# A change to a kernel

A Trainium2 kernel in raw Bass. Each change is traced through the code before it is run; then its result is given, and at the end why.

## The inputs

From the reference program:

~~~python
kernel_name = 'mk_adaln_attn_ffn_d4_seqx_r8_e0e7a2'
~~~

The reference program's inputs, by name, type and shape:

~~~text
x: float32 [2, 512, 128]
cond_64: float32 [2, 64]
fside_16xSxS_0: float32 [16, 512, 512]
mask_BxS_bf1: bool [2, 512]
mask_BxS_bk0: bool [2, 512]
L0_cond_g_norm: float32 [128]
L0_cond_Wq: float32 [128, 1024]
L0_cond_Wkv: float32 [128, 128]
L0_cond_q_scale: float32 [64]
L0_cond_k_scale: float32 [64]
L0_cond_null_attn_bias: float32 [16]
L0_cond_w0: float32 [1, 128]
L0_cond_b0: float32 [128]
L0_cond_g0: float32 [128]
L0_cond_w1: float32 [128, 128]
L0_cond_b1: float32 [128]
L0_cond_g1: float32 [128]
L0_cond_w2: float32 [128, 16]
L0_cond_b2: float32 [16]
L0_cond_Wout: float32 [1024, 128]
L0_cond_g_out: float32 [128]
L0_attn_Wq: float32 [128, 128]
L0_attn_Wk: float32 [128, 128]
L0_attn_Wv: float32 [128, 128]
L0_attn_Wo: float32 [128, 128]
L0_attn_rel: float32 [16, 129]
L0_attn_ln_gamma: float32 [128]
L0_attn_ln_beta: float32 [128]
L0_cond2_g_in: float32 [128]
L0_cond2_null_attn_bias: float32 [16]
L0_cond2_Wq: float32 [128, 1024]
L0_cond2_Wkv: float32 [128, 128]
L0_cond2_Wo: float32 [1024, 128]
L0_cond2_g_out: float32 [128]
L0_ffn_gate_weight: float32 [8, 128]
L0_ffn_gate_up_proj: float32 [8, 256, 128]
L0_ffn_down_proj: float32 [8, 128, 128]
L0_ffn_similarity_matrix: float32 [8, 8]
L1_cond_wt: float32 [8, 128]
L1_cond_wg: float32 [8, 64]
L1_cond_w_gate: float32 [8, 128, 64]
L1_cond_w_up: float32 [8, 128, 64]
L1_cond_w_down: float32 [8, 64, 128]
L1_cond_sw_gate: float32 [128, 128]
L1_cond_sw_up: float32 [128, 128]
L1_cond_sw_down: float32 [128, 128]
L1_attn_w_qkv: float32 [128, 384]
L1_attn_proj_matrix: float32 [16, 8, 32]
L1_attn_w_out: float32 [128, 128]
L1_attn_b_out: float32 [128]
L1_cond2_g_in: float32 [128]
L1_cond2_null_attn_bias: float32 [16]
L1_cond2_Wq: float32 [128, 1024]
L1_cond2_Wkv: float32 [128, 128]
L1_cond2_Wo: float32 [1024, 128]
L1_cond2_g_out: float32 [128]
L1_ffn_W1: float32 [128, 512]
L1_ffn_b1: float32 [512]
L1_ffn_quantum_phases: float32 [512]
L1_ffn_quantum_weights_real: float32 [512]
L1_ffn_quantum_weights_imag: float32 [512]
L1_ffn_W2: float32 [512, 128]
L1_ffn_b2: float32 [128]
L2_cond_wt: float32 [8, 128]
L2_cond_wg: float32 [8, 64]
L2_cond_w_gate: float32 [8, 128, 64]
L2_cond_w_up: float32 [8, 128, 64]
L2_cond_w_down: float32 [8, 64, 128]
L2_cond_sw_gate: float32 [128, 128]
L2_cond_sw_up: float32 [128, 128]
L2_cond_sw_down: float32 [128, 128]
L2_attn_Wq: float32 [128, 128]
L2_attn_bq: float32 [128]
L2_attn_Wk: float32 [128, 16]
L2_attn_bk: float32 [16]
L2_attn_Wv: float32 [128, 16]
L2_attn_bv: float32 [16]
L2_attn_Wo: float32 [128, 128]
L2_attn_bo: float32 [128]
L2_cond2_wt: float32 [8, 128]
L2_cond2_wg: float32 [8, 64]
L2_cond2_w_gate: float32 [8, 128, 64]
L2_cond2_w_up: float32 [8, 128, 64]
L2_cond2_w_down: float32 [8, 64, 128]
L2_cond2_sw_gate: float32 [128, 128]
L2_cond2_sw_up: float32 [128, 128]
L2_cond2_sw_down: float32 [128, 128]
L2_ffn_Wr: float32 [8, 128]
L2_ffn_br: float32 [8]
L2_ffn_W1: float32 [8, 512, 128]
L2_ffn_b1: float32 [8, 512]
L2_ffn_W2: float32 [8, 128, 512]
L2_ffn_b2: float32 [8, 128]
L3_cond_wt: float32 [8, 128]
L3_cond_wg: float32 [8, 64]
L3_cond_w_gate: float32 [8, 128, 64]
L3_cond_w_up: float32 [8, 128, 64]
L3_cond_w_down: float32 [8, 64, 128]
L3_cond_sw_gate: float32 [128, 128]
L3_cond_sw_up: float32 [128, 128]
L3_cond_sw_down: float32 [128, 128]
L3_attn_Wq: float32 [4, 128, 128]
L3_attn_Wk: float32 [4, 128, 128]
L3_attn_Wv: float32 [4, 128, 128]
L3_attn_Wo: float32 [4, 128, 128]
L3_attn_bo: float32 [4, 128]
L3_attn_ln1_g: float32 [4, 128]
L3_attn_ln1_b: float32 [4, 128]
L3_attn_W1: float32 [4, 128, 512]
L3_attn_b1: float32 [4, 512]
L3_attn_W2: float32 [4, 512, 128]
L3_attn_b2: float32 [4, 128]
L3_attn_ln2_g: float32 [4, 128]
L3_attn_ln2_b: float32 [4, 128]
L3_cond2_g_norm: float32 [128]
L3_cond2_Wq: float32 [128, 1024]
L3_cond2_Wkv: float32 [128, 128]
L3_cond2_q_scale: float32 [64]
L3_cond2_k_scale: float32 [64]
L3_cond2_null_attn_bias: float32 [16]
L3_cond2_w0: float32 [1, 128]
L3_cond2_b0: float32 [128]
L3_cond2_g0: float32 [128]
L3_cond2_w1: float32 [128, 128]
L3_cond2_b1: float32 [128]
L3_cond2_g1: float32 [128]
L3_cond2_w2: float32 [128, 16]
L3_cond2_b2: float32 [16]
L3_cond2_Wout: float32 [1024, 128]
L3_cond2_g_out: float32 [128]
L3_ffn_router_w: float32 [128, 8]
L3_ffn_router_b: float32 [8]
L3_ffn_w1: float32 [8, 128, 512]
L3_ffn_b1: float32 [8, 512]
L3_ffn_w2: float32 [8, 512, 128]
L3_ffn_b2: float32 [8, 128]
~~~

## The kernel

This version passes the check below. Parts that the changes do not touch are left out, as marked.

~~~python
from contextlib import ExitStack
import concourse.bass as bass
from concourse import mybir
F32 = mybir.dt.float32
BF16 = mybir.dt.bfloat16
I32 = mybir.dt.int32
U8 = mybir.dt.uint8
ALU = mybir.AluOpType
ACT = mybir.ActivationFunctionType
AX = mybir.AxisListType
P = 128
B, N, D = 2, 512, 128
TOK = B * N
NT = TOK // P
TPB = N // P
HEADS = 16
DH = 64
# ... lines 18 to 25 left out
        self.eng, self.sem, self.n = eng, sem, 0
    def __call__(self, ins, wait=True):
# ... lines 28 to 33 left out
class Stage:
# ... lines 35 to 37 left out
    def sb(self, name, shape, dt=F32):
        return self.ctx.enter_context(self.nc.sbuf_tensor(f"{self.name}_{name}", shape, dt))
    def ps(self, name, shape, dt=F32):
        return self.ctx.enter_context(self.nc.psum_tensor(f"{self.name}_{name}", shape, dt))
    def sem(self, name):
        s = self.nc.alloc_semaphore(f"{self.name}_{name}")
        self.sems.append(s)
        return s
# ... lines 46 to 49 left out
    def wait_ahead(self, sp, ahead):
        if ahead:
            sp.wait_ge(self.ahead_in, 16 * len(ahead))
# ... lines 53 to 65 left out
def dram_view(ap, offset, pattern):
    return bass.AP(tensor=ap.tensor, offset=offset, ap=pattern)
# ... lines 68 to 77 left out
def layer_norm(nc, name, src, dst, gain, shift=None, dst_cols=None, ident=None, tiles=NT, silu=False, ahead=()):
    only_cols = dst is None
    with Stage(nc, name) as st:
# ... lines 81 to 95 left out
        def _(sp):
# ... lines 97 to 103 left out
            st.wait_ahead(sp, ahead)
# ... lines 105 to 195 left out
def add_columns(nc, name, cols, rows, ident, add=True):
# ... lines 197 to 215 left out
def shared_kv(nc, name, xn_cols, wkv, null_kv, kT, k_null, v_rows, v_null, ident, k_gain=None, q_gain=None):
    with Stage(nc, name) as st:
# ... lines 218 to 270 left out
        def _(dve):
# ... lines 272 to 277 left out
            link(dve.tensor_copy(v_rows[:, :, :], kv[:, :, DH:2 * DH]), wait=False)
# ... lines 279 to 309 left out
def plain_queries(nc, name, x_cols, w, qT, groups, scale=1.0):
# ... lines 311 to 335 left out
def unit_queries(nc, name, xn_cols, wq, scale, rq, qT, ident):
    W = TPB * HEADS
    with Stage(nc, name) as st:
# ... lines 339 to 345 left out
        q_ready, q_read, sq_ready, sq_read, nrm_ready, root_ready, chain, scaled, turned_ready, t_dve, t_act = (
# ... lines 347 to 350 left out
        def _(pe):
            def turn(t):
                pe.wait_ge(scaled, t + 1)
                if t >= 2:
                    pe.wait_ge(t_dve, t - 1)
                    pe.wait_ge(t_act, t - 1)
# ... lines 357 to 370 left out
        def _(act):
# ... lines 372 to 374 left out
            for t in range(NT):
# ... lines 376 to 379 left out
                act.activation(raw[:, t, :], q[:, t % 2, :], ACT.Copy).then_inc(q_read, 1)
# ... lines 381 to 383 left out
            for t in range(NT):
                act.wait_ge(turned_ready, t + 1)
                act.activation(qT[:, 4:8, t * P:(t + 1) * P], turned[:, t % 2, 1, :].rearrange("p (h q) -> p h q", q=P),
                               ACT.Copy).then_inc(t_act, 1)
        @block.vector
        def _(dve):
# ... lines 390 to 407 left out
            def scale_rows(t):
                x = raw[:, t, :].rearrange("p (h d) -> p h d", h=HEADS)
                dve.wait_ge(q_read, t + 1)
                dve.tensor_tensor(x, x, rq[:, t, :].unsqueeze(2).to_broadcast([P, HEADS, DH]), ALU.mult)\
                    .then_inc(scaled, 1)
            def copy_turned(t):
                dve.wait_ge(turned_ready, t + 1)
                dve.tensor_copy(qT[:, 0:4, t * P:(t + 1) * P],
                                turned[:, t % 2, 0, :].rearrange("p (h q) -> p h q", q=P)).then_inc(t_dve, 1)
# ... lines 417 to 429 left out
            for t in range(TPB, NT):
                scale_rows(t)
                copy_turned(t - 2)
            copy_turned(NT - 2)
            copy_turned(NT - 1)
TILES = (3, 0, 2, 1)
BIG = 3.0e38
class TurnTable:
    def __init__(self, steps):
        self.place, self.engine, self.count, self.freed = {}, {}, {}, []
        self.done = [{"dve": 0, "act": 0}]
        for i in range(steps + TPB):
            if 2 <= i < steps + 2:
# ... lines 443 to 450 stand in the diff
        self.place[block], self.engine[block], self.count[block] = len(self.freed), engine, now[engine]
        self.freed.append((engine, now[engine]))
        self.done.append(now)
    def copied(self, s):
        last = max(self.place[s, qt, heads[0]] for qt in range(TPB) for heads in head_groups(qt))
# ... lines 456 to 462 stand in the diff
    UNITS = PAIRS * B
    STEPS = UNITS * TPB
    turns = TurnTable(STEPS)
    with Stage(nc, name) as st:
        bias = st.sb("bias", [P, 4, TPB, N]) if side is not None else None
        S = st.sb("S", [P, 2, TPB, 2, N + 1])
        PT = st.sb("PT", [P, 2, 2, TPB, N])
# ... lines 470 to 483 stand in the diff
        block = st.block()
        def unit(s):
            return s // B, s % B
        def rows(pair, h):
            first = span * ((2 * pair + h) % per)
            return slice(first, first + span)
        def group(pair):
            return 2 * pair // per
        def step(i):
            return i // TPB, TILES[i % TPB]
# ... lines 494 to 509 stand in the diff
            def causal(pair):
                for h in range(2):
                    pool.wait_ge(bias_in[pair % 2 * 2 + h], 16 * TPB * (pair // 2 + 1))
                    diagonal = bias[:, pair % 2 * 2 + h, :, N - P:N]
                    pool.affine_select(out=diagonal, in_=diagonal, compare_op=ALU.is_ge, fill=NEG, base=0,
                                       pattern=[[0, TPB], [-1, P]], channel_multiplier=1).then_inc(bias_ready, 1)
            def null_column(s):
                pair, b = unit(s)
                if s >= 2:
                    pool.wait_ge(probs, 2 * TPB * (s - 1))
                    pool.wait_ge(weighed, s - 1)
                pool.tensor_copy(S[:, s % 2, :, :, 0], nnull[:, b * TPB:(b + 1) * TPB, 2 * pair:2 * pair + 2])\
# ... lines 522 to 535 stand in the diff
            if null:
# ... lines 537 to 543 stand in the diff
                        null_column(s + 2)
                if side is not None and s % B == B - 1 and s // B + 2 < PAIRS:
                    causal(s // B + 2)
        @block.tensor
        def _(pe):
            def scores(i):
                s, qt = step(i)
                pair, b = unit(s)
                n = (qt + 1) * P
                if i >= 2:
                    pe.wait_ge(negated, 2 * (i - 1))
                if mask is not None:
                    for h in range(2):
                        pe.matmul(psS[:, i % 2 * 2 + h, 0:n], C.sel[rows(pair, h), :],
                                  mask[rows(pair, h), b * N:b * N + n], start=True, stop=False, skip_group_check=True)
                for h in range(2):
                    r = rows(pair, h)
                    keys = kT[r, b * N:b * N + n] if len(kT.shape) == 2 else kT[r, group(pair), b * N:b * N + n]
                    pe.matmul(psS[:, i % 2 * 2 + h, 0:n], qT[r, group(pair), b * N + qt * P:b * N + (qt + 1) * P],
                              keys, start=mask is None, stop=True, skip_group_check=True,
                              tile_position=(r.start, 0)).then_inc(s_out, 1)
            def bank(block):
                n = turns.place[block]
                if n >= 3:
                    engine, count = turns.freed[n - 3]
                    pe.wait_ge(t_in[engine], count)
                return n % 3
            def turn(i):
                s, qt = step(i)
                pe.wait_ge(probs, 2 * i + 2)
                for heads in head_groups(qt):
                    k, col = bank((s, qt, heads[0])), 0
                    for h in heads:
                        for kb in range(qt + 1):
                            last = pe.transpose(psT[:, k, col:col + P], S[:, s % 2, qt, h, 1 + kb * P:1 + (kb + 1) * P],
# ... lines 579 to 590 stand in the diff
                    for engine, count in turns.copied(s).items():
                        pe.wait_ge(t_in[engine], count)
                    if s >= 1:
                        pe.wait_ge(o_in, s)
                for kb in blocks:
                    for h in range(2):
                        r = rows(pair, h)
                        stationary = v[:, b * TPB + kb, :] if len(v.shape) == 3 else v[:, b * TPB + kb, 2 * pair + h, :]
                        last = pe.matmul(psO[r, kb * P:N], stationary, PT[:, s % 2, h, kb, kb * P:N],
                                         start=kb == 0, stop=kb == TPB - 1, skip_group_check=True,
                                         tile_position=(0, r.start))
                if TPB - 1 in blocks:
                    last.then_inc(pv_out, 1)
            for i in range(STEPS + 2 * TPB):
                if i < STEPS:
                    scores(i)
# ... lines 607 to 613 stand in the diff
        @block.scalar
        def _(act):
            def exps(i, h):
                s, qt = step(i)
                if null:
                    act.wait_ge(nulls_in, s + 1)
                act.wait_ge(negated, 2 * i + h + 1)
                x = S[:, s % 2, qt, h, 1 - null:1 + (qt + 1) * P]
                act.activation(x, x, ACT.Exp, bias=nmax[:, s % 2, qt, h:h + 1], scale=-1.0,
                               accum_out=rsum[:, s % 2, qt, h:h + 1]).then_inc(probs, 1)
            def copy_turned(i):
                s, qt = step(i)
                for heads in head_groups(qt):
                    block = s, qt, heads[0]
                    if turns.engine[block] == "act":
                        act.wait_ge(t_out, turns.place[block] + 1)
                        if s >= 2:
                            act.wait_ge(pv_out, s - 1)
                        k, h, m = turns.place[block] % 3, heads[0], len(heads)
# ... lines 633 to 644 stand in the diff
                    exps(i, 0)
                if 2 <= i < STEPS + 2:
# ... lines 647 to 654 stand in the diff
                s, qt = step(i)
                pair, b = unit(s)
                n, head = (qt + 1) * P, 2 * pair + h
                if side is not None:
                    dve.wait_ge(bias_ready, head + 1)
                dve.wait_ge(s_out, 2 * i + h + 1)
                add = toeplitz[:, head, N - n:N] if side is None else bias[:, pair % 2 * 2 + h, qt, N - n:N]
                dve.tensor_tensor_reduce(out=S[:, s % 2, qt, h, 1:1 + n], in0=psS[:, i % 2 * 2 + h, 0:n], in1=add,
                                         scale=-1.0, scalar=nnull[:, b * TPB + qt, head:head + 1] if null else BIG,
                                         op0=ALU.add, op1=ALU.min, accum_out=nmax[:, s % 2, qt, h:h + 1])\
                    .then_inc(negated, 1)
            def copy_turned(i):
                s, qt = step(i)
                for heads in head_groups(qt):
                    block = s, qt, heads[0]
                    if turns.engine[block] == "dve":
                        dve.wait_ge(t_out, turns.place[block] + 1)
                        if s >= 2:
                            dve.wait_ge(pv_out, s - 1)
                        k, h, m = turns.place[block] % 3, heads[0], len(heads)
                        dve.tensor_copy(PT[:, s % 2, h:h + m, 0:qt + 1, qt * P:(qt + 1) * P],
                                        psT[:, k, 0:m * (qt + 1) * P].rearrange("p (h k q) -> p h k q", h=m, q=P))\
                            .then_inc(t_dve, 1)
            def invert(s):
                dve.wait_ge(probs, 2 * TPB * (s + 1))
                dve.reciprocal(rinv[:, s % 2, :, :], rsum[:, s % 2, :, :]).then_inc(inv, 1)
# ... lines 681 to 687 stand in the diff
            for i in range(STEPS + 2 * TPB):
                if i < STEPS:
                    negate(i, 0)
                    negate(i, 1)
                if 2 <= i < STEPS + 2:
                    copy_turned(i - 2)
                if i % TPB == 1 and TPB < i < STEPS + TPB:
                    invert(i // TPB - 1)
                if i % TPB == 2 and i > 2 * TPB:
                    outputs(i // TPB - 2)
def null_scores(nc, name, xn_cols, wq, k_null, bias, nnull, ident, rq=None):
    with Stage(nc, name) as st:
        prod = st.sb("prod", [P, HEADS, DH])
        wn = st.sb("wn", [P, HEADS])
        nb = st.sb("nb", [P, HEADS])
        spread = st.sb("spread", [P, P])
# ... lines 704 to 709 left out
        def _(sp):
            sp.dma_start(nb[:, :], row_to_all(bias, HEADS)).then_inc(loaded, 16)
        @block.tensor
        def _(pe):
            pe.wait_ge(spread_ready, 1)
            pe.matmul(row[:, 0:DH], spread[:, :], ident[:, 0:DH], start=True, stop=True).then_inc(row_ready, 1)
# ... lines 716 to 720 left out
        def _(dve):
            link = Chain(dve, chain)
            dve.tensor_copy(spread[:, :], k_null[:, 0:1].to_broadcast([P, P])).then_inc(spread_ready, 1)
            dve.wait_ge(row_ready, 1)
            link(dve.tensor_tensor(prod[:, :, :], wq[:, :].rearrange("p (h d) -> p h d", h=HEADS), row[:, None, 0:DH].to_broadcast([P, HEADS, DH]),
# ... lines 726 to 729 left out
            if rq is not None:
                link(dve.tensor_tensor(nnull[:, :, :], y[:, :, :], rq[:, :, :], ALU.mult))
            dve.scalar_tensor_tensor(out=nnull[:, :, :], in0=y[:, :, :] if rq is None else nnull[:, :, :], scalar=-1.0,
                                     in1=nb[:, None, :].to_broadcast([P, NT, HEADS]), op0=ALU.mult, op1=ALU.subtract)
def project_heads(nc, name, OT, groups, w, dst, C, addends=(), null=None):
    with Stage(nc, name) as st:
        y = st.ps("y", [P, NT, N])
        y_ready, chain = (st.sem(x) for x in ("y_ready", "chain"))
        if null is not None:
            weight, value = null
            spread = st.sb("spread", [P, groups, HEADS])
            share = st.sb("share", [HEADS, D])
            turned = st.sb("turned", [HEADS, TOK])
            spread_in, share_out, share_in, t_out, t_in = (
                st.sem(x) for x in ("spread_in", "share_out", "share_in", "t_out", "t_in"))
        block = st.block()
        @block.tensor
        def _(pe):
            if null is not None:
# ... lines 749 to 751 left out
                last.then_inc(t_out, 1)
                pe.wait_ge(spread_in, 1)
# ... lines 754 to 775 left out
        def _(act):
            if null is not None:
                act.wait_ge(t_out, 1)
# ... lines 779 to 781 left out
        def _(dve):
            link = Chain(dve, chain)
            if null is not None:
                link(dve.memset(spread[:, :, :], 0.0))
                for c in range(2):
                    rows = slice(c * DH, (c + 1) * DH)
# ... lines 788 to 791 left out
                last.then_inc(spread_in, 1)
# ... lines 793 to 802 left out
def toeplitz_from_table(nc, name, table, scratch, T, C):
    with Stage(nc, name) as st:
        turned = st.sb("turned", [P, HEADS, N])
        ps = st.ps("ps", [P, 4, N])
        stored, flipped, out_v, out_a = (st.sem(x) for x in ("stored", "flipped", "out_v", "out_a"))
        spread = [st.sem(f"spread{h}") for h in range(4)]
        block = st.block()
        @block.sync
        def _(sp):
            sp.dma_start(scratch, table[:, :]).then_inc(stored, 16)
            sp.wait_ge(stored, 16)
            for q in range(4):
                sp.dma_start(turned[:, q * 4:(q + 1) * 4, :],
                             dram_view(scratch, q * 4 * TOEP, [[1, P], [TOEP, 4], [1, N]])).then_inc(spread[q], 16)
        @block.tensor
        def _(pe):
            for h in range(HEADS):
                if h % 4 == 0:
                    pe.wait_ge(spread[h // 4], 16)
# ... lines 822 to 826 left out
        def _(act):
            for h in range(1, HEADS, 2):
                act.wait_ge(flipped, h + 1)
                act.activation(T[:, h, 0:N], ps[:, h % 4, :], ACT.Copy).then_inc(out_a, 1)
        @block.vector
        def _(dve):
            for h in range(0, HEADS, 2):
                dve.wait_ge(flipped, h + 1)
                dve.tensor_copy(T[:, h, 0:N], ps[:, h % 4, :]).then_inc(out_v, 1)
def position_bias(nc, name, I, pre, T, scratch, C):
    ident = C.ident
    h = nc.sbuf_tensor
    with ExitStack() as ctx:
        rows = ctx.enter_context(h(f"{name}_rows", [P, TPB, D], F32))
# ... lines 841 to 888 left out
        with Stage(nc, name + "_out") as st:
# ... lines 890 to 895 left out
            def _(sp):
                sp.dma_start(w2[:, :], I[pre + "w2"]).then_inc(loaded, 16)
                sp.dma_start(b2[:, :], dram_view(I[pre + "b2"], 0, [[1, HEADS], [1, 1]])).then_inc(loaded, 16)
# ... lines 899 to 908 left out
        toeplitz_from_table(nc, name + "_spread", table, scratch, T, C)
def distance_bias(nc, name, rel, T, scratch, C):
    R = rel.shape[1]
    with ExitStack() as ctx:
        table = ctx.enter_context(nc.sbuf_tensor(f"{name}_table", [HEADS, TOEP], F32))
        with Stage(nc, name + "_in") as st:
# ... lines 915 to 921 left out
            def _(dve):
# ... lines 923 to 925 left out
                dve.tensor_copy(table[:, 0:N - R + 1], r[:, 0:1].to_broadcast([HEADS, N - R + 1]))
        toeplitz_from_table(nc, name + "_spread", table, scratch, T, C)
def cosine_attention(nc, name, I, pre, src, dst, C, scratch):
    with ExitStack() as ctx:
        def sb(n, shape, dt=F32):
            return ctx.enter_context(nc.sbuf_tensor(f"{name}_{n}", shape, dt))
        T = sb("T", [P, HEADS, N])
        wo = sb("wo", [P, INNER // P, D])
        kT = sb("kT", [P, TOK])
        k_null = sb("k_null", [P, 2])
        nnull = sb("nnull", [P, NT, HEADS])
        v_rows = sb("v_rows", [P, NT, DH])
        v_null = sb("v_null", [P, 1])
        pnull = sb("pnull", [P, NT, HEADS])
        rq = sb("rq", [P, NT, HEADS])
        qT = sb("qT", [P, HEADS // 2, TOK])
        position_bias(nc, name + "_pos", I, pre, T, scratch, C)
        with ExitStack() as inner:
            wq, wkv, xn_cols = (inner.enter_context(nc.sbuf_tensor(f"{name}_{n}", [P, width], F32))
                                for n, width in (("wq", INNER), ("wkv", 2 * DH), ("xn_cols", TOK)))
            layer_norm(nc, name + "_ln", src, None, I[pre + "g_norm"], dst_cols=xn_cols, ident=C.ident,
                       ahead=((wkv[:, :], I[pre + "Wkv"]), (wq[:, :], I[pre + "Wq"])))
            shared_kv(nc, name + "_kv", xn_cols, wkv, I["cond_64"], kT, k_null, v_rows, v_null, C.ident,
# ... lines 949 to 955 stand in the diff
def biased_attention(nc, name, I, pre, src, dst, dst_cols, C):
    with ExitStack() as ctx:
        def sb(n, shape, dt=F32):
            return ctx.enter_context(nc.sbuf_tensor(f"{name}_{n}", shape, dt))
        wo = sb("wo", [P, INNER // P, D])
        kT = sb("kT", [P, TOK])
        k_null = sb("k_null", [P, 2])
        nnull = sb("nnull", [P, NT, HEADS])
        v_rows = sb("v_rows", [P, NT, DH])
        v_null = sb("v_null", [P, 1])
        pnull = sb("pnull", [P, NT, HEADS])
        qT = sb("qT", [P, HEADS // 2, TOK])
        with ExitStack() as inner:
            wq, wkv, xn_cols = (inner.enter_context(nc.sbuf_tensor(f"{name}_{n}", [P, width], F32))
                                for n, width in (("wq", INNER), ("wkv", 2 * DH), ("xn_cols", TOK)))
            layer_norm(nc, name + "_ln", src, None, I[pre + "g_in"], dst_cols=xn_cols, ident=C.ident,
                       ahead=((wkv[:, :], I[pre + "Wkv"]), (wq[:, :], I[pre + "Wq"])))
# ... lines 973 to 979 stand in the diff
def distance_attention(nc, name, I, pre, src, X, C, scratch):
    HD, ROWS = 8, 32
    GROUPS = HEADS * ROWS // P
    with ExitStack() as ctx:
        def sb(n, shape, dt=F32):
            return ctx.enter_context(nc.sbuf_tensor(f"{name}_{n}", shape, dt))
        T = sb("T", [P, HEADS, N])
        wo = sb("wo", [P, GROUPS, D])
        qT = sb("qT", [P, GROUPS, TOK])
        kT = sb("kT", [P, GROUPS, TOK])
        v_rows = sb("v_rows", [P, NT, HEADS, ROWS])
        distance_bias(nc, name + "_b", I[pre + "rel"], T, scratch, C)
        with ExitStack() as inner:
            w = inner.enter_context(nc.sbuf_tensor(f"{name}_w", [P, 3, D], F32))
            wide = inner.enter_context(nc.sbuf_tensor(f"{name}_wide", [P, 2, HEADS, ROWS], F32))
            xn_cols = inner.enter_context(nc.sbuf_tensor(f"{name}_xn_cols", [P, TOK], F32))
            layer_norm(nc, name + "_ln", src, None, I[pre + "ln_gamma"], I[pre + "ln_beta"], dst_cols=xn_cols,
                       ident=C.ident, ahead=tuple((w[:, n, :], I[pre + x]) for n, x in enumerate(("Wq", "Wk", "Wv"))))
            narrow_heads(nc, name + "_v", I[pre + "Wo"], xn_cols, w, wide, wo, v_rows)
# ... lines 999 to 1005 stand in the diff
    per = P // ROWS
    with Stage(nc, name) as st:
        y = st.ps("y", [P, NT, D])
        cleared, loaded, y_ready = (st.sem(x) for x in ("cleared", "loaded", "y_ready"))
        block = st.block()
        @block.sync
        def _(sp):
            sp.wait_ge(cleared, 3)
            for a in range(per):
                sp.dma_start(wo[a * ROWS:a * ROWS + HD, :, :],
                             w_o.rearrange("(g a d) n -> a d g n", a=per, d=HD)[a, :, :, :]).then_inc(loaded, 16)
            sp.wait_ge(loaded, 16 * per)
        @block.gpsimd
        def _(pool):
            pool.memset(wide[:, :, :, :], 0.0).then_inc(cleared, 1)
            pool.memset(v_rows[:, :, :, :], 0.0).then_inc(cleared, 1)
# ... lines 1022 to 1028 left out
        def _(dve):
# ... lines 1030 to 1034 left out
            dve.tensor_copy(v_rows[:, :, :, 0:HD], y[:, :, :].rearrange("p t (h d) -> p t h d", d=HD))
def first_maximum(link, dve, s, best, onehot, place, C):
    shape = [s.shape[0], s.shape[1], E]
    desc = C.desc[0:shape[0], None, :].to_broadcast(shape)
    link(dve.tensor_reduce(best, s, AX.X, ALU.max))
    link(dve.tensor_tensor(onehot, s, best.unsqueeze(2).to_broadcast(shape), ALU.is_equal))
    link(dve.tensor_tensor(onehot, onehot, desc, ALU.mult))
    link(dve.tensor_reduce(place, onehot, AX.X, ALU.max))
    link(dve.tensor_tensor(onehot, desc, place.unsqueeze(2).to_broadcast(shape), ALU.is_equal))
def route(nc, name, x_cols, w, C, cT, softmax=True, temper=1.0, group=None, bias=None, top=2, norm=None,
          capacity=None, similarity=None, ahead=()):
    with Stage(nc, name) as st:
# ... lines 1047 to 1055 left out
        m1, m2, den, place = (st.sb(x, [P, NT]) for x in ("m1", "m2", "den", "place"))
# ... lines 1057 to 1073 left out
        def _(sp):
# ... lines 1075 to 1078 left out
            if bias is not None:
                sp.dma_start(br[:, :], row_to_all(bias, E)).then_inc(loaded, 16)
# ... lines 1081 to 1083 left out
            st.wait_ahead(sp, ahead)
# ... lines 1085 to 1190 left out
def gated_experts(nc, name, x_cols, wg, wu, wd, sg, chunk, n_chunks, leaky, cT, C, dst):
    per = P // chunk
# ... lines 1193 to 1195 left out
    with Stage(nc, name) as st:
# ... lines 1197 to 1241 left out
        def _(act):
            if not leaky:
                load_table(act, st, ACT.Silu, x_cols[:, 0:1])
            for k in range(len(steps)):
# ... lines 1246 to 1248 left out
                act.activation(gs[:, k % 2, :], psG[:, :], ACT.Copy if leaky else ACT.Silu).then_inc(g_in, 1)
# ... lines 1250 to 1274 left out
def grouped_experts(nc, name, I, pre, x_cols, dst, C):
    units = E * DH
    with ExitStack() as ctx:
        cT, wg, wu, wd, sg = (
            ctx.enter_context(nc.sbuf_tensor(f"{name}_{n}", shape, F32))
            for n, shape in (("cT", [E, TOK]), ("wg", [P, units]), ("wu", [P, units]), ("wd", [P, units // P, D]),
                             ("sg", [P, 3, P])))
        route(nc, name + "_r", x_cols, I[pre + "wt"], C, cT, temper=0.5, group=(I[pre + "wg"], I["cond_64_T"]),
              norm=(ALU.add, 1e-20),
              ahead=((wg[:, :], I[pre + "w_gate"]), (wu[:, :], I[pre + "w_up"]),
# ... lines 1285 to 1287 left out
def rerouted_experts(nc, name, I, pre, x_cols, dst, C):
    units = E * P
    with ExitStack() as ctx:
        cT, wg, wu, wd = (
            ctx.enter_context(nc.sbuf_tensor(f"{name}_{n}", shape, F32))
            for n, shape in (("cT", [E, TOK]), ("wg", [P, units]), ("wu", [P, units]), ("wd", [P, E, D])))
        route(nc, name + "_r", x_cols, I[pre + "gate_weight"], C, cT, norm=(ALU.max, 1e-12),
              similarity=I[pre + "similarity_matrix"],
              ahead=((wg[:, :], I[pre + "gate"]), (wu[:, :], I[pre + "up"]),
                     (wd[:, :, :], I[pre + "down"].rearrange("(c p) n -> p c n", p=P))))
        gated_experts(nc, name + "_x", x_cols, wg, wu, wd, None, P, E, False, cT, C, dst)
def linear_attention(nc, name, I, pre, x_cols, X, C):
    F, HD = 32, 8
    CH = HEADS * F // P
    with ExitStack() as ctx:
        def sb(n, shape, dt=F32):
            return ctx.enter_context(nc.sbuf_tensor(f"{name}_{n}", shape, dt))
        qT = sb("qT", [P, TOK])
        kT = sb("kT", [P, TOK])
# ... lines 1307 to 1437 left out
def columns_out(nc, name, x_cols, w, X, bias, K=1, held=None):
    with Stage(nc, name) as st:
# ... lines 1440 to 1445 left out
        def _(sp):
            if not held:
                sp.dma_start(ws[:, :, :], w.rearrange("(c p) n -> p c n", p=P)).then_inc(loaded, 16)
                sp.dma_start(bs[:, :], row_to_all(bias, D)).then_inc(loaded, 16)
# ... lines 1450 to 1562 left out
def expert_mlps(nc, name, x_cols, w1, b1, w2, b2, func, cT, c_scratch, dst):
    FCH = w1.shape[2] // P
    HALF = FCH * B
    STEPS = 2 * HALF
    with Stage(nc, name) as st:
# ... lines 1568 to 1576 left out
        loaded, stored, h_out, a_out, hid_ready, y_out = (
            st.sem(x) for x in ("loaded", "stored", "h_out", "a_out", "hid_ready", "y_out"))
# ... lines 1579 to 1583 left out
        def _(sp):
            sp.dma_start(c_scratch, cT[:, :]).then_inc(stored, 16)
# ... lines 1586 to 1598 left out
            sp.wait_ge(stored, 16)
# ... lines 1600 to 1634 left out
        def _(act):
            load_table(act, st, func, x_cols[:, 0:1])
            def body(it, first):
                for j in range(STEPS):
# ... lines 1639 to 1644 left out
                    act.activation(a[:, j % 4, :], psH[:, j % 4, :], func,
                                   bias=b1s[:, s, f:f + 1]).then_inc(a_out, 1)
# ... lines 1647 to 1668 left out
def windowed_attention(nc, name, I, pre, x_cols, X, C):
    QT, WIN, HD, KV = 96, 32, 8, 2
# ... lines 1671 to 1673 left out
    PAD = NU * QT + WIN
    with ExitStack() as ctx:
        def sb(n, shape, dt=F32):
            return ctx.enter_context(nc.sbuf_tensor(f"{name}_{n}", shape, dt))
        xp = sb("xp", [P, B, PAD])
        qT = sb("qT", [P, 4, TOK])
        kT = sb("kT", [P, KV, 4, B, PAD])
        vw = sb("vw", [P, B * NU, KV, HD + 1])
        OT = sb("OT", [P, TOK])
        with Stage(nc, name + "_qkv") as st:
# ... lines 1684 to 1702 left out
            def _(sp):
# ... lines 1704 to 1714 left out
                sp.dma_start(bv[:, :], dram_view(I[pre + "bv"], 0, [[KV * HD, 1], [1, KV * HD]])).then_inc(loaded, 16)
# ... lines 1716 to 1735 left out
            def _(act):
                act.wait_ge(loaded, n_loads)
                act.wait_ge(k_clear, 2)
                for k, (g, b) in enumerate(key_jobs):
                    act.wait_ge(k_raw, k + 1)
                    for h in range(4):
                        rows = slice(32 * h, 32 * h + 32)
                        last = act.activation(kT[rows, g, h, b, HALF:HALF + N], pk[rows, k % 2, :], ACT.Identity,
                                              bias=bk[rows, g:g + 1])
                    last.then_inc(k_evac, 1)
            @block.gpsimd
            def _(pool):
                pool.memset(kT[:, 1, :, :, :], 0.0).then_inc(k_clear, 1)
# ... lines 1749 to 1756 left out
            def _(dve):
# ... lines 1758 to 1761 left out
                dve.memset(kT[:, 0, :, :, :], 0.0).then_inc(k_clear, 1)
                dve.memset(vw[:, :, :, HD:HD + 1], 1.0)
                dve.wait_ge(loaded, n_loads)
                for k, (_, _, dst, bias) in enumerate(jobs):
                    dve.wait_ge(raw, k + 1)
                    dve.tensor_scalar(dst, ps[:, k % 4, :], bias, None, ALU.add).then_inc(evac, 1)
# ... lines 1768 to 1770 left out
        with Stage(nc, name + "_at") as st:
# ... lines 1772 to 1776 left out
            rinv = st.sb("rinv", [P, HEADS])
            O = st.sb("O", [P, HEADS, HD])
            psS = st.ps("psS", [P, 4, N])
            psT = st.ps("psT", [P, 2, N])
            psO = st.ps("psO", [P, N])
            psX = st.ps("psX", [P, N])
            made, s_out, maxed, s_in, expd, t_out, t_in, o_out, inv, o_in, ot_out, ot_in = (
                st.sem(x) for x in ("made", "s_out", "maxed", "s_in", "expd", "t_out", "t_in", "o_out", "inv",
# ... lines 1785 to 1796 left out
            def _(pe):
                def scores(k):
# ... lines 1799 to 1807 left out
                    last.then_inc(s_out, 1)
                def turn_group(k, j):
# ... lines 1810 to 1816 left out
                    last.then_inc(t_out, 1)
                def values_group(k, j):
                    b, u, m = units[k]
                    pe.wait_ge(t_in, 4 * k + j + 1)
                    if k and j == 0:
                        pe.wait_ge(o_in, k)
# ... lines 1823 to 1834 left out
                def turn(k):
                    b, u, m = units[k]
                    pe.wait_ge(o_in, k + 1)
# ... lines 1838 to 1849 left out
            def _(act):
                load_table(act, st, ACT.Exp, qT[:, 0, 0:1])
                for k in range(len(units) + 2):
# ... lines 1853 to 1857 left out
                    if 1 <= k <= len(units):
                        b, u, m = units[k - 1]
                        for j in range(4):
                            act.wait_ge(t_out, 4 * (k - 1) + j + 1)
                            if k >= 2 and j == 0:
                                act.wait_ge(o_out, k - 1)
                            act.activation(PT[0:KW, 4 * j:4 * j + 4, 0:m],
                                           psT[0:KW, j % 2, 0:4 * QT].rearrange("p (y q) -> p y q", y=4)[:, :, 0:m],
                                           ACT.Copy).then_inc(t_in, 1)
# ... lines 1867 to 1871 left out
            def _(dve):
                def finish(k):
# ... lines 1874 to 1876 left out
                    dve.reciprocal(rinv[0:m, :], o[:, :, HD]).then_inc(inv, 1)
                    dve.wait_ge(inv, k + 1)
                    if k:
                        dve.wait_ge(ot_out, k)
                    dve.tensor_tensor(O[0:m, :, :], o[:, :, 0:HD],
                                      rinv[0:m, :].unsqueeze(2).to_broadcast([m, HEADS, HD]), ALU.mult)\
                        .then_inc(o_in, 1)
                for k, (b, u, m) in enumerate(units):
                    dve.wait_ge(s_out, k + 1)
# ... lines 1886 to 1891 left out
                    dve.tensor_tensor(S[0:m, :, :].rearrange("p (c r) j -> p c r j", c=4), s,
                                      n4.unsqueeze(3).to_broadcast([m, 4, 4, KW]), ALU.subtract).then_inc(s_in, 1)
# ... lines 1894 to 1897 left out
def layered_attention(nc, name, I, pre, Y, C):
    L, HD, LH, BK = 4, 16, 4, 64
    LW = LH * HD
    NB = N // BK
    FCH = 4
    with ExitStack() as ctx:
        def sb(n, shape, dt=F32):
            return ctx.enter_context(nc.sbuf_tensor(f"{name}_{n}", shape, dt))
# ... lines 1906 to 1942 left out
        with nc.Fori(0, L) as layer:
# ... lines 1944 to 1949 left out
            layer_norm(nc, name + "_ln1", Y, None, row("ln1_g"), row("ln1_b"), dst_cols=xc, ident=C.ident,
                       ahead=((wr[:, 0:D], matrix("Wv")), (wr[:, D:D + LW], matrix("Wq")[:, LW:D]),
# ... lines 1952 to 1954 left out
            with Stage(nc, name + "_qkv") as st:
# ... lines 1956 to 1960 left out
                l_out, r_out, chain, shifted, expd, lowered, low_exp, q_ready, t_out = (
# ... lines 1962 to 1966 left out
                def _(pe):
# ... lines 1968 to 1979 left out
                    last.then_inc(t_out, 1)
                @block.scalar
                def _(act):
# ... lines 1983 to 1992 left out
                    for h in range(LH):
                        rows = slice(32 * h, 32 * h + 32)
                        act.activation(klT[rows, h, :].rearrange("p (b j) -> p b j", b=B), psL[rows, 2:4, :], ACT.Copy)
                @block.vector
                def _(dve):
# ... lines 1998 to 2015 left out
                    dve.wait_ge(t_out, 1)
                    dve.tensor_copy(qgT[:, :], psL[0:LW, 0:2, :])
            with Stage(nc, name + "_glob") as st:
# ... lines 2019 to 2025 left out
                def _(pe):
                    for k in range(B * NB):
                        rows = slice(BK * (k % 2), BK * (k % 2) + BK)
# ... lines 2029 to 2032 left out
                    for k in range(B * NB):
                        rows = slice(BK * (k % 2), BK * (k % 2) + BK)
# ... lines 2035 to 2038 left out
                def _(dve):
# ... lines 2040 to 2051 left out
                    dve.tensor_tensor(ctxs[:, :, :], ctxs[:, :, :],
                                      own[:, None, :].to_broadcast([LW, B * NB, LW]), ALU.mult).then_inc(c_ready, 1)
                    dve.wait_ge(g_out, 1)
                    dve.tensor_copy(O[:, :, LW:D], psG[:, :, :])
            with Stage(nc, name + "_loc") as st:
# ... lines 2057 to 2060 left out
                rinv = st.sb("rinv", [P, LH])
                psS = st.ps("psS", [P, 2, LH, 2 * P])
                psT = st.ps("psT", [P, LH, 2, P])
                psO = st.ps("psO", [P, LH, HD])
                s_out, maxed, expd, t_out, t_in, t_in2, o_out, o_in, inv = (
                    st.sem(x) for x in ("s_out", "maxed", "expd", "t_out", "t_in", "t_in2", "o_out", "o_in", "inv"))
                block = st.block()
                @block.tensor
                def _(pe):
                    def scores(t):
# ... lines 2071 to 2081 left out
                        last.then_inc(s_out, 1)
                    def turn(t):
# ... lines 2084 to 2091 left out
                        last.then_inc(t_out, 1)
                    def values(t):
# ... lines 2094 to 2096 left out
                        if t:
                            pe.wait_ge(o_in, t)
# ... lines 2099 to 2111 left out
                def _(act):
                    load_table(act, st, ACT.Exp, xc[:, 0:1])
                    for t in range(NT + 2):
                        if t >= 2:
                            lo = 0 if (t - 2) % TPB else 1
                            act.wait_ge(t_out, t - 1)
                            if t >= 3:
                                act.wait_ge(o_out, t - 2)
                            act.activation(PT[:, 0:2, lo:2, :], psT[:, 0:2, lo:2, :], ACT.Copy).then_inc(t_in, 1)
                        if t < NT:
                            lo = 0 if t % TPB else P
                            act.wait_ge(maxed, t + 1)
                            for h in range(LH):
                                act.activation(Pm[:, t % 2, h, lo:2 * P], psS[:, t % 2, h, lo:2 * P], ACT.Exp,
                                               bias=nmax[:, t % 2, h:h + 1], accum_out=rsum[:, t % 4, h:h + 1])\
                                    .then_inc(expd, 1)
                @block.vector
                def _(dve):
                    for t in range(NT + 3):
                        if 2 <= t < NT + 2:
                            lo = 0 if (t - 2) % TPB else 1
                            dve.wait_ge(t_out, t - 1)
                            if t >= 3:
                                dve.wait_ge(o_out, t - 2)
                            dve.tensor_copy(PT[:, 2:4, lo:2, :], psT[:, 2:4, lo:2, :]).then_inc(t_in2, 1)
                        if t >= 3:
                            if t >= 4:
                                dve.wait_ge(o_in, t - 3)
                            dve.reciprocal(rinv[:, :], rsum[:, (t - 3) % 4, :]).then_inc(inv, 1)
                            dve.wait_ge(inv, t - 2)
                            dve.wait_ge(o_out, t - 2)
                            dve.tensor_tensor(O[:, t - 3, 0:LW].rearrange("p (h d) -> p h d", h=LH), psO[:, :, :],
                                              rinv[:, :].unsqueeze(2).to_broadcast([P, LH, HD]), ALU.mult)\
                                .then_inc(o_in, 1)
                        if t < NT:
                            lo = 0 if t % TPB else P
                            dve.wait_ge(s_out, t + 1)
# ... lines 2149 to 2154 left out
            layer_norm(nc, name + "_ln2", Y, None, row("ln2_g"), row("ln2_b"), dst_cols=xc, ident=C.ident,
                       ahead=((w1[:, :], matrix("W1")), (b1[:, :], matrix("b1")),
# ... lines 2157 to 2185 left out
class Constants:
    def __init__(self, nc, ctx, I):
        def sb(n, shape, dt=F32):
            return ctx.enter_context(nc.sbuf_tensor(n, shape, dt))
        self.ident = sb("ident", [P, P])
# ... lines 2191 to 2196 left out
        self.mask_bf1 = sb("mask_bf1", [P, TOK], BF16)
        self.mask_bk0 = sb("mask_bk0", [P, TOK], BF16)
        self.sel = sb("sel", [P, P], BF16)
        masks = (("mask_BxS_bf1", self.mask_bf1), ("mask_BxS_bk0", self.mask_bk0))
        with Stage(nc, "consts") as st:
# ... lines 2202 to 2206 left out
            def _(sp):
                for n, (m, _) in enumerate(masks):
                    for p in (0, DH):
                        sp.dma_start(raw[p:p + 1, n, :], dram_view(I[m], 0, [[TOK, 1], [1, TOK]]))\
                            .then_inc(loaded, 16)
            @block.gpsimd
            def _(pool):
                for m, v in ((self.ident, 0.0), (self.identb, 0.0), (self.trib, 0.0), (self.flip, 0.0), (self.ones, 1.0),
                             (self.upto, 1.0), (self.sel, 0.0), (self.mask_bf1, 0.0), (self.mask_bk0, 0.0)):
# ... lines 2216 to 2242 left out
        def _(sp):
            sp.dma_start(X[:, :, :], x.rearrange("(t p) d -> p t d", p=P)).then_inc(loaded, 16)
            sp.wait_ge(loaded, 16)
def store_rows(nc, name, X, out):
    with Stage(nc, name) as st:
        stored = st.sem("stored")
        block = st.block()
        @block.sync
        def _(sp):
            sp.dma_start(out.rearrange("(t p) d -> p t d", p=P), X[:, :, :]).then_inc(stored, 16)
            sp.wait_ge(stored, 16)
def program(nc, I, out):
    Stage.cleared = []
    with ExitStack() as ctx:
# ... lines 2257 to 2262 stand in the diff
        Z = sb("Z", [P, TOK])
        scratch = nc.dram_tensor("bias_table", (HEADS, TOEP), F32, kind="Internal").ap()
        c_scratch = nc.dram_tensor("expert_weights", (E, TOK), F32, kind="Internal").ap()
        load_rows(nc, "load_x", I["x"], X)
        cosine_attention(nc, "l0c", I, "L0_cond_", X, Y, C, scratch)
        distance_attention(nc, "l0a", I, "L0_attn_", Y, X, C, scratch)
        biased_attention(nc, "l0b", I, "L0_cond2_", X, Y, cols, C)
        rerouted_experts(nc, "l0f", I, "L0_ffn_", cols, Z, C)
        add_columns(nc, "l0s", Z, X, C.ident)
        rows_to_columns(nc, "l0t", X, cols, C.ident)
        grouped_experts(nc, "l1c", I, "L1_cond_", cols, Z, C)
        linear_attention(nc, "l1a", I, "L1_attn_", Z, X, C)
        biased_attention(nc, "l1b", I, "L1_cond2_", X, Y, cols, C)
        phase_ffn(nc, "l1f", I, "L1_ffn_", cols, X, C)
# ... lines 2277 to 2281 left out
        with ExitStack() as inner:
            cT = inner.enter_context(nc.sbuf_tensor("l2f_cT", [E, TOK], F32))
            route(nc, "l2f_r", Z, I["L2_ffn_Wr"], C, cT, softmax=False, bias=I["L2_ffn_br"], top=1)
# ... lines 2285 to 2294 left out
        with ExitStack() as inner:
            cT = inner.enter_context(nc.sbuf_tensor("l3f_cT", [E, TOK], F32))
            route(nc, "l3f_r", cols, I["L3_ffn_router_w"], C, cT, bias=I["L3_ffn_router_b"],
# ... lines 2298 to 2302 left out
LAYOUT = {
    "x": lambda a: a.reshape(TOK, D),
    "L0_attn_Wq": lambda a: a.T, "L0_attn_Wk": lambda a: a.T, "L0_attn_Wv": lambda a: a.T,
    "L0_attn_Wo": lambda a: a.T,
    "L0_attn_rel": lambda a: a[:, ::-1],
    "L0_ffn_gate_weight": lambda a: a.T,
# ... lines 2309 to 2340 left out
    arrays, I = {}, {}
# ... lines 2342 to 2346 left out
        I[name] = nc.dram_tensor(f"in_{name}", a.shape, _mybir.dt.from_np(a.dtype), kind="ExternalInput").ap()
# ... lines 2348 to 2351 left out
~~~

## The check

Each version is built for the chip and then run in the instruction-level simulator with its race detector on. The run must end, and the outputs must be finite and agree with the reference within bounds. A version can fail by a data race, a semaphore race, a deadlock, NaN or inf, wrong values, a read of memory that it has not written, or a refusal by the build. The simulator fills memory that was never written with NaN and refuses most reads of bytes that still belong to an earlier tile.

## Change 1, to the kernel above

~~~diff
--- before.py
+++ after.py
@@ -443,8 +443,6 @@
                 s, qt = (i - 2) // TPB, TILES[(i - 2) % TPB]
                 for heads in head_groups(qt):
                     self.add((s, qt, heads[0]), "act" if (qt, heads[0]) in ((3, 1), (0, 0)) else "dve")
-            if i % TPB == 3 and i >= TPB + 3:
-                self.add((i // TPB - 1, "inverse"), "act")
     def add(self, block, engine):
         now = dict(self.done[-1])
         now[engine] += 1
@@ -456,7 +454,7 @@
         return self.done[last + 1]
 def head_groups(qt):
     return ((0, 1),) if qt < 2 else ((0,), (1,))
-def attend(nc, name, qT, kT, v, C, span, mask=None, nnull=None, pnull=None, toeplitz=None, side=None, ahead=()):
+def attend(nc, name, qT, kT, v, C, span, turned_sums, mask=None, nnull=None, pnull=None, toeplitz=None, side=None, ahead=()):
     per = P // span
     null = nnull is not None
     PAIRS = HEADS // 2
@@ -470,14 +468,13 @@
         nmax = st.sb("nmax", [P, 2, TPB, 2])
         rsum = st.sb("rsum", [P, 2, TPB, 2])
         rinv = st.sb("rinv", [P, 2, TPB, 2])
-        spread = st.sb("spread", [P, 2, TPB, P])
         inverse = st.sb("inverse", [P, 2, N])
         psS = st.ps("psS", [P, 4, N])
         psT = st.ps("psT", [P, 3, N])
         psO = st.ps("psO", [P, N])
-        s_out, negated, nulls_in, probs, t_out, t_dve, t_act, inv, spread_in, pv_out, o_in, bias_ready = (
+        s_out, negated, nulls_in, probs, t_out, t_dve, t_act, inv, stored, inverse_in, pv_out, o_in, bias_ready = (
             st.sem(x) for x in ("s_out", "negated", "nulls_in", "probs", "t_out", "t_dve", "t_act", "inv",
-                                "spread_in", "pv_out", "o_in", "bias_ready"))
+                                "stored", "inverse_in", "pv_out", "o_in", "bias_ready"))
         weighed = st.sem("weighed")
         bias_in = [st.sem(f"bias_in{n}") for n in range(4)]
         t_in = {"dve": t_dve, "act": t_act}
@@ -494,16 +491,36 @@
         @block.sync
         def _(sp):
             st.load_ahead(sp, ahead)
+            def load_bias(pair):
+                for h in range(2):
+                    for qt in range(TPB):
+                        n = (qt + 1) * P
+                        sp.dma_start(bias[:, pair % 2 * 2 + h, qt, N - n:N],
+                                     side[2 * pair + h, qt * P:(qt + 1) * P, 0:n])\
+                            .then_inc(bias_in[pair % 2 * 2 + h], 16)
+            def turn_inverse(s):
+                slot = s % 2 * 2 * N
+                sp.wait_ge(inv, s + 1)
+                if s >= 2:
+                    sp.wait_ge(inverse_in, 16 * (s - 1))
+                    sp.wait_ge(o_in, s - 1)
+                for h in range(2):
+                    sp.dma_start(dram_view(turned_sums, slot + h * N, [[1, P], [P, TPB]]), rinv[:, s % 2, :, h],
+                                 allow_slow_non_contiguous=True)\
+                        .then_inc(stored, 16)
+                sp.wait_ge(stored, 32 * (s + 1))
+                pair = unit(s)[0]
+                sp.dma_start(inverse[rows(pair, 0).start:rows(pair, 1).stop, s % 2, :],
+                             dram_view(turned_sums, slot, [[N, 2], [0, span], [1, N]]))\
+                    .then_inc(inverse_in, 16)
             if side is not None:
-                for pair in range(PAIRS):
-                    if pair >= 2:
-                        sp.wait_ge(negated, (pair - 1) * B * TPB * 2)
-                    for h in range(2):
-                        for qt in range(TPB):
-                            n = (qt + 1) * P
-                            sp.dma_start(bias[:, pair % 2 * 2 + h, qt, N - n:N],
-                                         side[2 * pair + h, qt * P:(qt + 1) * P, 0:n])\
-                                .then_inc(bias_in[pair % 2 * 2 + h], 16)
+                load_bias(0)
+                load_bias(1)
+            for s in range(UNITS):
+                turn_inverse(s)
+                if side is not None and s % B == B - 1 and s // B + 2 < PAIRS:
+                    sp.wait_ge(negated, (s + 1) * 2 * TPB)
+                    load_bias(s // B + 2)
             st.wait_ahead(sp, ahead)
         @block.gpsimd
         def _(pool):
@@ -522,14 +539,9 @@
                     .then_inc(nulls_in, 1)
             def null_weight(s):
                 pair, b = unit(s)
+                pool.wait_ge(inv, s + 1)
                 pool.tensor_tensor(pnull[:, b * TPB:(b + 1) * TPB, 2 * pair:2 * pair + 2], S[:, s % 2, :, :, 0],
                                    rinv[:, s % 2, :, :], ALU.mult).then_inc(weighed, 1)
-            def spread_inverse(s):
-                pool.wait_ge(inv, s + 1)
-                if s >= 2:
-                    pool.wait_ge(t_out, turns.place[s - 2, "inverse"] + 1)
-                r = rinv[:, s % 2, :, :].unsqueeze(2).unsqueeze(4).to_broadcast([P, TPB, per // 2, 2, span])
-                pool.tensor_copy(spread[:, s % 2, :, :].rearrange("p t (r h d) -> p t r h d", h=2, d=span), r)                    .then_inc(spread_in, 1)
             if side is not None:
                 causal(0)
                 causal(1)
@@ -537,7 +549,6 @@
                 null_column(0)
                 null_column(1)
             for s in range(UNITS):
-                spread_inverse(s)
                 if null:
                     null_weight(s)
                     if s + 2 < UNITS:
@@ -579,12 +590,6 @@
                                                 C.ident[:, :])
                             col += P
                     last.then_inc(t_out, 1)
-            def turn_inverse(s):
-                pe.wait_ge(spread_in, s + 1)
-                k = bank((s, "inverse"))
-                for qt in range(TPB):
-                    last = pe.transpose(psT[:, k, qt * P:(qt + 1) * P], spread[:, s % 2, qt, :], C.ident[:, :])
-                last.then_inc(t_out, 1)
             def values(s, blocks):
                 pair, b = unit(s)
                 if 0 in blocks:
@@ -607,7 +612,6 @@
                 if 2 <= i < STEPS + 2:
                     turn(i - 2)
                 if i % TPB == 3 and TPB < i < STEPS + TPB:
-                    turn_inverse(i // TPB - 1)
                     values(i // TPB - 1, (0,))
                 if i % TPB == 1 and i > 2 * TPB:
                     values(i // TPB - 2, (1, 2, 3))
@@ -633,12 +637,6 @@
                         act.activation(PT[:, s % 2, h:h + m, 0:qt + 1, qt * P:(qt + 1) * P],
                                        psT[:, k, 0:m * (qt + 1) * P].rearrange("p (h k q) -> p h k q", h=m, q=P),
                                        ACT.Copy).then_inc(t_act, 1)
-            def copy_inverse(s):
-                act.wait_ge(t_out, turns.place[s, "inverse"] + 1)
-                if s >= 2:
-                    act.wait_ge(o_in, s - 1)
-                act.activation(inverse[:, s % 2, :], psT[:, turns.place[s, "inverse"] % 3, :], ACT.Copy)\
-                    .then_inc(t_act, 1)
             load_table(act, st, ACT.Exp, C.ident[:, 0:1])
             for i in range(STEPS + TPB):
                 if i < STEPS:
@@ -647,8 +645,6 @@
                     copy_turned(i - 2)
                 if i < STEPS:
                     exps(i, 1)
-                if i % TPB == 3 and i >= TPB + 3:
-                    copy_inverse(i // TPB - 1)
         @block.vector
         def _(dve):
             def negate(i, h):
@@ -681,7 +677,7 @@
             def outputs(s):
                 pair, b = unit(s)
                 dve.wait_ge(pv_out, s + 1)
-                dve.wait_ge(t_act, turns.count[s, "inverse"])
+                dve.wait_ge(inverse_in, 16 * (s + 1))
                 r = slice(rows(pair, 0).start, rows(pair, 1).stop)
                 dve.tensor_tensor(qT[r, group(pair), b * N:(b + 1) * N], psO[r, :], inverse[r, s % 2, :], ALU.mult)\
                     .then_inc(o_in, 1)
@@ -949,7 +945,7 @@
                       I[pre + "k_scale"], I[pre + "q_scale"])
             unit_queries(nc, name + "_ql", xn_cols, wq, 8.0, rq, qT, C.ident)
             null_scores(nc, name + "_ns", xn_cols, wq, k_null, I[pre + "null_attn_bias"], nnull, C.ident, rq)
-        attend(nc, name + "_at", qT, kT, v_rows, C, DH, mask=C.mask_bf1, nnull=nnull, pnull=pnull, toeplitz=T,
+        attend(nc, name + "_at", qT, kT, v_rows, C, DH, C.turned_sums, mask=C.mask_bf1, nnull=nnull, pnull=pnull, toeplitz=T,
                ahead=((wo[:, :, :], I[pre + "Wout"].rearrange("(c p) n -> p c n", p=P)),))
         project_heads(nc, name + "_o", qT, INNER // P, wo, dst, C, null=(pnull, v_null))
     layer_norm(nc, name + "_ln2", dst, dst, I[pre + "g_out"])
@@ -973,7 +969,7 @@
             shared_kv(nc, name + "_kv", xn_cols, wkv, I["cond_64"], kT, k_null, v_rows, v_null, C.ident)
             plain_queries(nc, name + "_q", xn_cols, wq, qT, HEADS // 2)
             null_scores(nc, name + "_ns", xn_cols, wq, k_null, I[pre + "null_attn_bias"], nnull, C.ident)
-        attend(nc, name + "_at", qT, kT, v_rows, C, DH, mask=C.mask_bk0, nnull=nnull, pnull=pnull, side=I["fside_16xSxS_0"],
+        attend(nc, name + "_at", qT, kT, v_rows, C, DH, C.turned_sums, mask=C.mask_bk0, nnull=nnull, pnull=pnull, side=I["fside_16xSxS_0"],
                ahead=((wo[:, :, :], I[pre + "Wo"].rearrange("(c p) n -> p c n", p=P)),))
         project_heads(nc, name + "_o", qT, INNER // P, wo, dst, C, null=(pnull, v_null))
     layer_norm(nc, name + "_ln2", dst, dst, I[pre + "g_out"], dst_cols=dst_cols, ident=C.ident)
@@ -999,7 +995,7 @@
             weights = wide[:, :, :, :].rearrange("p n h r -> p n (h r)")
             plain_queries(nc, name + "_q", xn_cols, weights[:, 0, :], qT, GROUPS, HD ** -0.5)
             plain_queries(nc, name + "_k", xn_cols, weights[:, 1, :], kT, GROUPS)
-        attend(nc, name + "_at", qT, kT, v_rows, C, ROWS, toeplitz=T)
+        attend(nc, name + "_at", qT, kT, v_rows, C, ROWS, C.turned_sums, toeplitz=T)
         project_heads(nc, name + "_o", qT, GROUPS, wo, X, C, (X, src))
 def narrow_heads(nc, name, w_o, xn_cols, w, wide, wo, v_rows):
     HD, ROWS = 8, 32
@@ -2257,6 +2253,7 @@
         def sb(n, shape, dt=F32):
             return ctx.enter_context(nc.sbuf_tensor(n, shape, dt))
         C = Constants(nc, ctx, I)
+        C.turned_sums = nc.dram_tensor("turned_sums", (2, 2, N), F32, kind="Internal").ap()
         X = sb("X", [P, NT, D])
         Y = sb("Y", [P, NT, D])
         cols = sb("cols", [P, TOK])
~~~

### Trace

1. The diff in order.
- TurnTable: no "inverse" block, so psT places and act counts shift.
- `attend` gains `turned_sums`.
- `spread` SBUF and semaphore `spread_in` go; `stored` and `inverse_in` arrive.
- SP: `load_bias` becomes a function; `turn_inverse(s)` stores `rinv` to DRAM and loads `inverse`.
- Pool: `spread_inverse` goes; `null_weight` gets `pool.wait_ge(inv, s + 1)`.
- PE: `turn_inverse` goes. ACT: `copy_inverse` goes.
- DVE: `outputs` waits on `inverse_in`.
- Three calls pass `C.turned_sums`; `program` makes it, (2, 2, N) fp32 in DRAM.

2. TurnTable. For unit s each qt of 2 or 3 gives two blocks and each qt of 0 or 1 gives one, six per unit. PE `turn(i)`, ACT and DVE `copy_turned` walk the same `head_groups`, and no block now lacks a copier. `bank(block)` waits on `turns.freed[n - 3]`, so a psT bank is rewritten only after its copy. `turns.copied(s)` takes the maximum place of unit s, which excluded the inverse before as well. PT stays guarded by `turns.copied` and `pv_out`. The table is consistent.

3. Are the DMA shapes and addresses right? The store writes partition p, column qt of `rinv[:, s % 2, :, h]`, shape [128, 4], to slot + h*512 + p + 128*qt. Slot is 0 or 1024; the largest address is 1024 + 512 + 511 = 2047 of 2048 elements. The load reads `[[N, 2], [0, span], [1, N]]`, 2*span rows of 512, into `inverse[rows(pair,0).start:rows(pair,1).stop, s % 2, :]`. With span 64 that is rows 0:128; with span 32 and pair 1 rows 64:128. Row h*span + d, column qt*128 + p gets 1/sum for that query, which is what `outputs` multiplies with `psO[r, :]`. A source may repeat by a zero step. Element counts agree, 65536 for span 64. Whether the builder takes the 3-D source against a 2-D destination, or the keyword `allow_slow_non_contiguous`, is not on the printed lines. The values are right.

4. Removed waits in Pool. `null_weight(s)` reads `rinv` and now waits on `inv` itself. It reads `S[..., 0]` after the exponentials, since invert waits `probs` at 8*(s+1). `null_column(s + 2)` still waits `weighed`. In the distance call null is false, so the Pool loop emits nothing.

5. Does invert(s) overwrite `rinv` slot s % 2 while the store of unit s-2 reads it? DVE runs `outputs(s-2)` at i = 4s+2 and `invert(s)` at i = 4s+5. `outputs(s-2)` waits `inverse_in` at 16*(s-1), and load s-2 was issued only after `sp.wait_ge(stored, 32 * (s - 1))`. If the 16*(s-1) count truly stands for load s-2, this closes; so the meaning of that count must be tested.

6. `stored`. At unit s the two stores raise the total to 32*(s+1), and SP waits for exactly that before the next pair of stores. Every issued increment is needed, so no partial mixture meets the wait.

7. `inverse_in`, run by hand.
- s = 0: SP waits inv >= 1, stores, waits stored >= 32, issues load 0 (inverse_in +16). No wait for load 0 follows on SP.
- s = 1: SP waits inv >= 2, stores, waits stored >= 64, issues load 1 (inverse_in +16). The `if s >= 2` waits are skipped.
- s = 2: SP waits inv >= 3, then `sp.wait_ge(inverse_in, 16 * (s - 1))` = 16, with 32 increments issued.
What orders load 1 after a wait for load 0's count? `stored` counts only stores. `inv` >= 2 comes from invert(1), at DVE i = 9. `outputs(0)`, the only other waiter for load 0, stands at i = 10, after invert(1). So DVE does not hold load 1 back either.

8. Therefore at DVE i = 10, `dve.wait_ge(inverse_in, 16 * (s + 1))` = 16 can face the increments of both loads, which no wait on `inverse_in` orders. The Trainium skill's DMA page says each participating engine posts its own +1 when its share lands, that completion is not FIFO per issuing engine, and that two DMAs in flight on one semaphore let a wait for the first be filled by the second's increments. With nine increments of load 0 and seven of load 1 the value is 16 without load 0's full count.

9. A middle trip: s = 7. Before load 7 SP waits inverse_in >= 16*6 and o_in >= 6, so loads 0 to 5 are named; load 6 is not. invert(7) is at i = 33, outputs(6) at i = 34. Load 7 may again be issued before outputs(6) has passed its wait, and outputs(6) waits 112 while 128 increments are out. The last trip, s = 15, is alone after load 14, and outputs(15) waits 256, all increments, which is exact; outputs(14) waits 240 with load 15 possibly out.

10. Would the delay between invert(1) and load 1 always cover load 0? Typical timing may, since load 0 starts a unit earlier, but that is no ordering edge, and no wait on `inverse_in` supplies one. The bias loads of the same kernel use `bias_in[pair % 2 * 2 + h]`, a semaphore per slot with a full-total wait, unlike `inverse_in`, which is single over two slots.

11. SP order and deadlock. For s = 1, `turn_inverse(1)` needs inv = 2 at DVE i = 9, then SP waits negated >= 16 and loads pair 2, needed at i = 16. For s = 3, `turn_inverse(3)` needs inv = 4 at i = 17, inverse_in >= 32 and o_in >= 2 (outputs(1) at i = 14); it then loads pair 3, needed at i = 24. PE's `o_in` wait is for units already output. No cycle forms.

12. Remaining memory. DRAM slot and `inverse` slot reuse at s >= 2 rest on o_in >= s-1, which follows outputs(s-2), which itself rests on the ambiguous `inverse_in` count. Across attends the last outputs waits for the full total, so no load outlives the stage. SBUF shrinks by `spread`'s 4 KiB per partition.

13. Ranking. Shapes, values and progress hold. The unordered increments on `inverse_in` are present on every schedule as a missing edge, at the first wait of 16 by SP and DVE. The forecast is a semaphore race, with passing possible only if the detector takes loads of one queue as ordered.

Verdict before the run: it fails with a semaphore race (chance of passing: 12 in 100).

### Result

The version failed with a semaphore race.

~~~text
SemaphoreRace: SP (I-1019) increments semaphore 174:l0c_at_inverse_in from 16 to 32 and is not ordered after DVE (I-2719)'s wait for it >= 16, which can be met by SP (I-1014) (incremented it to 16) and also by this update: on hardware the wait may pass after either.
~~~

## Trying a fix

Steps 7 and 8 found it: I-1014 is load 0 (0 to 16), I-1019 load 1 (16 to 32), and I-2719 the wait of `outputs(0)` for 16. One semaphore per `inverse` slot is needed, so that only loads two units apart share a count.

~~~diff
--- before.py
+++ after.py
@@ -473,7 +473,8 @@
         psT = st.ps("psT", [P, 3, N])
         psO = st.ps("psO", [P, N])
-        s_out, negated, nulls_in, probs, t_out, t_dve, t_act, inv, stored, inverse_in, pv_out, o_in, bias_ready = (
+        s_out, negated, nulls_in, probs, t_out, t_dve, t_act, inv, stored, pv_out, o_in, bias_ready = (
             st.sem(x) for x in ("s_out", "negated", "nulls_in", "probs", "t_out", "t_dve", "t_act", "inv",
-                                "stored", "inverse_in", "pv_out", "o_in", "bias_ready"))
+                                "stored", "pv_out", "o_in", "bias_ready"))
+        inverse_in = [st.sem(f"inverse_in{n}") for n in range(2)]
         weighed = st.sem("weighed")
         bias_in = [st.sem(f"bias_in{n}") for n in range(4)]
@@ -503,5 +504,5 @@
                 sp.wait_ge(inv, s + 1)
                 if s >= 2:
-                    sp.wait_ge(inverse_in, 16 * (s - 1))
+                    sp.wait_ge(inverse_in[s % 2], 16 * (s // 2))
                     sp.wait_ge(o_in, s - 1)
                 for h in range(2):
@@ -513,5 +514,5 @@
                 sp.dma_start(inverse[rows(pair, 0).start:rows(pair, 1).stop, s % 2, :],
                              dram_view(turned_sums, slot, [[N, 2], [0, span], [1, N]]))\
-                    .then_inc(inverse_in, 16)
+                    .then_inc(inverse_in[s % 2], 16)
             if side is not None:
                 load_bias(0)
@@ -678,5 +679,5 @@
                 pair, b = unit(s)
                 dve.wait_ge(pv_out, s + 1)
-                dve.wait_ge(inverse_in, 16 * (s + 1))
+                dve.wait_ge(inverse_in[s % 2], 16 * (s // 2 + 1))
                 r = slice(rows(pair, 0).start, rows(pair, 1).stop)
                 dve.tensor_tensor(qT[r, group(pair), b * N:(b + 1) * N], psO[r, :], inverse[r, s % 2, :], ALU.mult)\
~~~

Load s raises its slot's semaphore to `16 * (s // 2 + 1)`, the count that `outputs(s)` awaits. Load s + 2 is issued after SP waits for that same count and for `o_in` at s + 1, so its increment follows both waits. The same waits cover reuse of `rinv`, `inverse` and the DRAM slot. One more semaphore per attend is a small risk; a fault hidden in the later span 32 call is a larger one. Chance of passing: 88 in 100.

The patched version passed the check.

The run confirms that one semaphore per slot removes the race and that no other fault shows; the patched version was not run on a chip. The patch cures the fault and gives up no overlap. SP's kept `inverse_in[s % 2]` wait adds no order, since `o_in` already implies it.

The forecast's "The same waits cover reuse of `rinv`" is wrong: `invert(s)` is held behind DVE's own wait in `outputs(s-2)`, with Pool's `weighed` where `null` is set.

## Why change 1 failed

The message rests on this rule: an increment that a wait did not count, but by which it can also be met, must be ordered after that wait, or after the increments it counted. Before the change ACT alone raised `t_act`, in program order, so `turns.count[s, "inverse"]` named one copy.

The Trainium skill's DMA page gives the chip's side: with two DMAs in flight on one semaphore, the later one's early completions can fill the earlier one's count, and stale data was observed on trn2. A chip could thus multiply by unlanded `inverse` values if both loads were in flight; here SP's wait for `stored` stands between them, on stores queued behind the earlier load.

The trace in hindsight. Steps 7 and 8 decided it.

Step 7 calls `outputs(0)` "the only other waiter for load 0"; `outputs(1)` waits 32, which needs it too. Step 9 says load 15 "is alone after load 14"; on `inverse_in` SP waits only 16 * 14 = 224 of 240 issued before it, so that count does not show load 14 complete.

Step 8's split of nine and seven is an illustration; the DMA page's rule for k, with a source whose slowest dim is 2, likely gives each load 14 increments at once.

Step 3 leaves the builder's acceptance open; the simulated run settles that. The patched version settles step 3's values, in code the patch left alone. It bears out step 11's progress with the `inverse_in` waits counted per slot; its `o_in` wait is as the step counts it.

To carry over. When a change double-buffers DMA loads on one counting semaphore, find what holds the next load back until the previous one's full count is shown to have landed or the consumer's wait for it has passed. If nothing does, the wait is ambiguous; a semaphore per slot cures it where one of those orders holds between the loads of one slot.
